# A change to a kernel

A Trainium2 kernel in raw Bass. Each change is traced through the code before it is run; then its result is given, and at the end why.

## The inputs

The reference program's inputs, by name, type and shape:

~~~text
L0_attn_x: float32 [2, 1024, 128]
L0_attn_W_qkv_v: float32 [32, 128]
L0_attn_W_qkv_u: float32 [384, 32]
L0_attn_W_o_v: float32 [32, 128]
L0_attn_W_o_u: float32 [128, 32]
L0_ffn_gate_w: float32 [128, 32]
L0_ffn_shared_gate_w: float32 [128, 256]
L0_ffn_shared_up_w: float32 [128, 256]
L0_ffn_shared_down_w: float32 [256, 128]
L0_ffn_routed_gate_w: float32 [32, 128, 256]
L0_ffn_routed_up_w: float32 [32, 128, 256]
L0_ffn_routed_down_w: float32 [32, 256, 128]
~~~

## The kernel

This version passes the check below. Parts that the changes do not touch are left out, as marked.

~~~python
from contextlib import ExitStack
import concourse.bass as bass
from concourse import mybir
F32 = mybir.dt.float32
BF16 = mybir.dt.bfloat16
I32 = mybir.dt.int32
U32 = mybir.dt.uint32
ALU = mybir.AluOpType
ACT = mybir.ActivationFunctionType
AX_X = mybir.AxisListType.X
P = 128
BANK = 512
TILES = 16
QUADS = TILES // 4
TOKENS = TILES * P
EXPERTS = 32
INNER = 256
WROW = 3 * INNER
PAGE = P // 2
TURNS = EXPERTS
SLOTS = 2 * TURNS * PAGE
assert (TOKENS - 1) // PAGE <= TURNS
ROW = P + 4
BLANKS = 4
BATCH_TILES = TILES // 2
# ... lines 26 to 32 left out
SEQ = 1024
GH = 4
GROUPS = 2 * HEADS // GH
UNITS = 2 * GROUPS
CHUNKS = SEQ // P
# ... lines 38 to 40 left out
STEPS = CHUNKS * GH
# ... lines 42 to 48 left out
SCALE = float(HD) ** -0.5
HEAD_OF_STEP = (2, 3, 0, 1)
GROUP_OF = [u // 2 for u in range(UNITS // 2)] + [STACKS + u % STACKS for u in range(UNITS // 2)]
HALF_OF = [u % 2 for u in range(UNITS // 2)] + [u // STACKS for u in range(UNITS // 2)]
# ... lines 53 to 59 stand in the diff
def blocks_beside(u, c):
    at = [MBLOCKS * (u + 1) + AHEAD + 2 * c + i for i in range(2)]
    return [j for j in at if j < MBLOCKS * UNITS]
# ... lines 63 to 68 left out
def bank_users():
    users, core, late = [(("m", 0), SCORE_BANKS[0])], 1, 0
    for u in range(UNITS):
        for c in range(CHUNKS):
# ... lines 73 to 79 left out
            if c == O_CHUNK and u:
                users.append((("o", u - 1), O_LATE if u == UNITS - 1 else SCORE_BANKS[core % 3]))
                core += 1
            if c == M_CHUNK and u + 1 < UNITS:
                users.append((("m", u + 1), M_LATE if u == UNITS - 2 else SCORE_BANKS[core % 3]))
                core += 1
    return users + [(("o", UNITS - 1), SCORE_BANKS[0])]
# ... lines 87 to 104 left out
def build(nc, x_in, w_qkv_v, w_qkv_ut, w_o_v, w_o_ut, gate_w, sh_gate, sh_up, sh_down, r_gate, r_up, r_down, out):
# ... lines 106 to 110 left out
    with ExitStack() as ctx:
# ... lines 112 to 120 left out
        bank = [pair[i // 2][:, i % 2 * BANK:(i % 2 + 1) * BANK] for i in range(4)]
        bank += [ctx.enter_context(nc.psum_tensor(f"bank{i}", [P, BANK], F32))[:, :] for i in range(4, 8)]
        w_exp = sb("w_exp", [P, EXPERTS * WROW])
        w_sh = sb("w_sh", [P, WROW])
        gate_sb = sb("gate_sb", [P, EXPERTS])
# ... lines 126 to 131 left out
        xres = sb("xres", [P, TILES, P])
        xn = sb("xn", [P, TILES, ROW])
        xnT = sb("xnT", [P, TOKENS])
        y_back = xnT[:, :].rearrange("p (t h) -> p t h", h=P)
        identf = sb("identf", [P, P])
        identb = sb("identb", [P, P], BF16)
        before = sb("before", [P, P], BF16)
        onesb = sb("onesb", [P, P], BF16)
# ... lines 140 to 142 left out
        slot_tile = sb("slot_tile", [P, 1])
        zeros = sb("zeros", [P, EXPERTS + 1])
        empty_row = sb("empty_row", [P, ROW])
        stats = sb("stats", [P, TILES, 6])
        mv = sb("mv", [P, TILES, 2])
        var = sb("var", [P, TILES])
        seed = sb("seed", [P, TILES], I32)
        rstd = sb("rstd", [P, TILES])
        newton = sb("newton", [P, TILES])
        shift = sb("shift", [P, TILES])
        top = sb("top", [P, TILES])
# ... lines 154 to 156 left out
        count_i = sb("count_i", [P, EXPERTS], I32)
        spare_to = sb("spare_to", [P, 2 * EXPERTS + 1])
        spare_at = sb("spare_at", [P, EXPERTS])
        first_slot = sb("first_slot", [P, TILES])
        base_e = sb("base_e", [P, EXPERTS])
        full_to = sb("full_to", [P, EXPERTS])
        count_2 = sb("count_2", [P, EXPERTS], I32)
        more_i = sb("more_i", [P, EXPERTS + 1], I32)
        spare_2 = sb("spare_2", [P, EXPERTS])
        base_2 = sb("base_2", [P, EXPERTS])
        below = sb("below", [P, 2 * EXPERTS])
        eid = sb("eid", [P, 1])
        eid_wrap = sb("eid_wrap", [P, 1])
# ... lines 170 to 186 left out
        by_tile = lambda a: a.rearrange("p (t e) -> p t e", e=EXPERTS)
        v_grp = [arena2[:, i] for i in range(2)]
        v_all = sb("v_all", [P, GROUPS, CHUNKS * GH * (HD + 1)])
        v_all5 = v_all[:, :, :].rearrange("p g (c h d) -> p g c h d", c=CHUNKS, h=GH)
# ... lines 191 to 194 left out
        hit = [by_tile(flat2[:, 0:512]), by_tile(late[0][:, 0:512])]
        cand = [by_tile(flat2[:, 512:1024]), by_tile(late[0][:, 512:1024])]
        place = [by_tile(flat2[:, 1024:1536]), by_tile(late[1][:, 0:512])]
        onehot = [flat2[:, 1536:1792].bitcast(BF16), late[1][:, 512:768].bitcast(BF16)]
# ... lines 199 to 214 left out
        rstd_ready = sem("rstd_ready")
        xn_ready = sem("xn_ready")
# ... lines 217 to 220 left out
        logits_ready = sem("logits_ready")
        top_ready = sem("top_ready")
        escore_ready = sem("escore_ready")
        onehot_ready = sem("onehot_ready")
        ranks_ready = sem("ranks_ready")
        eid_ready = sem("eid_ready")
        eid_row = sem("eid_row")
        woff_ready = sem("woff_ready")
        slots_ready = sem("slots_ready")
# ... lines 230 to 269 left out
        pv_done = sem("pv_done")
# ... lines 271 to 277 left out
        stored = sem("stored")
        xn_tile = lambda t: xn[:, t, 0:P]
        quad = lambda g: slice(4 * g, 4 * g + 4)
# ... lines 281 to 291 stand in the diff
        v_bank = lambda i: bank[(2, 3, 6, 7)[i]]
        values_src = lambda i: v_bank(i).rearrange("p (c g h d) -> p g c h d", c=4, g=HEADS // GH, h=GH)
        values_dst = lambda i, g: v_all5[:, i // 2 * GH + g, 4 * (i % 2):4 * (i % 2) + 4, :, 0:HD]
        block = ctx.enter_context(nc.Block())
        @block.sync
        def _(sp):
            for g in range(QUADS):
                sp.dma_start(xres[:, quad(g), :], quad_rows(x_rows, g)).then_inc(x_loaded[g], 16)
            for dst, src in ((gate_sb[:, :], gate_w), (w_sh[:, 0:INNER], sh_gate), (w_sh[:, INNER:2 * INNER], sh_up),
# ... lines 301 to 304 left out
            sp.dma_start(rows_dram[0].rearrange("(p j k) r -> p j (k r)", p=P, k=BLANKS),
                         blank_rows.unsqueeze(1).broadcast_to([P, SLOTS // P // BLANKS, BLANKS * ROW])).then_inc(prefilled[0], 16)
            w3 = w_exp[:, :].rearrange("p (e w) -> p e w", w=WROW)
# ... lines 308 to 313 left out
            def ffn(n):
                sp.wait_ge(scattered, 16 * TILES * (n + 1))
                def clear(j):
                    sp.dma_start(rows_dram[1][bass.ds(j * P, P), :], empty_row[:, :]).then_inc(prefilled[1], 16)
                def load(j, r):
                    at_least(sp, xeT_ps, n * TURNS + j - 3)
                    at_least(sp, ids_done, n * TURNS + j - 3)
                    sp.dma_start(xe[r][:, :], rows_dram[n].rearrange("(s q) r -> s q r", s=2)[:, bass.ds(j * PAGE, PAGE), :]).then_inc(xe_loaded[r], 16)
# ... lines 322 to 333 left out
                for g in range(QUADS):
                    sp.dma_start(y_back[:, quad(g), :], quad_rows(y_dram[n], g)).then_inc(y_loaded[g], 16)
            def attention():
# ... lines 337 to 347 left out
                def load_stacks(g):
                    r = g % STACKS
                    for a in range(2):
                        row = HALF * a
                        for part, n in enumerate(Q_OF_K):
                            rows = slice(row, row + n * HD)
# ... lines 354 to 358 left out
                            sp.dma_start(k_stack[r][rows, :, :].rearrange("p l t -> p (l t)"),
                                         k.unsqueeze(1).broadcast_to([HD, n, 2 * SEQ])).then_inc(stack_loaded[r], 16)
# ... lines 361 to 382 left out
                for u in range(1, UNITS):
                    load_m(u)
                    done = (u - 1) // 2
                    if u % 2 and 1 <= done <= STACKS:
                        sp.wait_ge(pv_done, CHUNKS * 2 * done)
# ... lines 388 to 391 left out
            for g in range(QUADS):
                sp.wait_ge(out_ready, g + 1)
                sp.dma_start(quad_rows(out_rows, g), xres[:, quad(g), :]).then_inc(stored, 16)
            sp.wait_ge(stored, 16 * QUADS)
        @block.gpsimd
        def _(pool):
            own = Tally(pool_own)
# ... lines 399 to 405 left out
            nc.gpsimd.memset(before[:, :], 1.0)
            nc.gpsimd.memset(onesb[:, :], 1.0)
            nc.gpsimd.memset(zeros[:, :], 0.0)
            nc.gpsimd.memset(spare_to[:, 0:1], 0.0)
            nc.gpsimd.iota(xn[:, :, P:ROW].bitcast(I32), pattern=[[BATCH_TILES * P, 2], [1, BATCH_TILES], [0, 4]],
                           base=0, channel_multiplier=BATCH_TILES)
            nc.gpsimd.iota(slot_tile_i[:, :], pattern=[[0, 1]], base=0, channel_multiplier=PAGE)
            w = own.done(nc.gpsimd.iota(iota_i[:, :], pattern=[[-1, EXPERTS]], base=EXPERTS, channel_multiplier=0))
# ... lines 414 to 417 left out
                                    base=0, pattern=[[-1, P]], channel_multiplier=1)
            nc.gpsimd.affine_select(out=before[:, :], in_=before[:, :], compare_op=ALU.is_gt, fill=0.0,
                                    base=0, pattern=[[1, P]], channel_multiplier=-1)
# ... lines 421 to 427 stand in the diff
                        w = own.done(nc.gpsimd.memset(k_stack[i][top:top + HALF // 2, :, :].bitcast(I32), TWO_BF16_ONES))
                        pool.wait_ge(pool_own, w)
                pool.sem_inc(stacks_cleared, 1)
            def ffn(n):
                pool.wait_ge(prefilled[n], 16 * (1, TURNS)[n])
                for t in range(TILES):
                    if t % 4 == 0:
                        pool.wait_ge(slots_ready, n * QUADS + t // 4 + 1)
# ... lines 436 to 441 stand in the diff
                    nc.gpsimd.indirect_dma_start(
                        y_dram[n], bass.IndirectOffsetOnAxis(slot_token[:, r:r + 1].bitcast(U32), 0),
                        yb[r % 4][:, :], None, bounds_check=TOKENS - 1, oob_is_err=False).then_inc(y_stored[r % 4], 16)
# ... lines 445 to 447 left out
            def attention():
                pool.wait_ge(xn_ready, QUADS + 1)
# ... lines 450 to 452 left out
                pool.wait_ge(pool_own, own.done(last))
                def values(u):
                    src = v_all[:, GROUP_OF[u], :].rearrange("p (c h d) -> p c h d", c=CHUNKS, h=GH)
                    nc.gpsimd.tensor_copy(v_grp[u % 2][:, :, :, 0:HD + 1], src).then_inc(vgrp_ready, 1)
                def m_parts(u):
# ... lines 458 to 462 left out
                    pool.wait_ge(pool_own, own.done(nc.gpsimd.tensor_tensor(mpart_of(0), zero, m, ALU.subtract)))
                    pool.wait_ge(pool_own, own.done(nc.gpsimd.tensor_tensor(rest, m, mpart_of(0), ALU.add)))
                    pool.wait_ge(pool_own, own.done(nc.gpsimd.tensor_tensor(mpart_of(1), zero, rest, ALU.subtract)))
                    pool.wait_ge(pool_own, own.done(nc.gpsimd.tensor_tensor(rest, rest, mpart_of(1), ALU.add)))
                    nc.gpsimd.tensor_tensor(mpart_of(2), zero, rest, ALU.subtract).then_inc(mparts_ready, 1)
                def rest(i):
                    pool.wait_ge(part0_sb, i + 1)
                    nc.gpsimd.tensor_tensor(rest_sb[i % 2], rest_sb[i % 2], part_sb[i % 4][:, 0, :],
                                            ALU.subtract).then_inc(rest_pool_ready, 1)
                def part2(i):
                    pool.wait_ge(part1_sb, i + 1)
                    nc.gpsimd.tensor_tensor(part_sb[i % 4][:, 2, :], rest_sb[i % 2], part_sb[i % 4][:, 1, :],
                                            ALU.subtract).then_inc(part2_sb, 1)
# ... lines 476 to 487 left out
                for u in range(1, UNITS):
                    m_parts(u)
# ... lines 490 to 496 stand in the diff
        @block.scalar
        def _(act):
            def xnT_out(use, g, b):
# ... lines 500 to 506 stand in the diff
                        nc.scalar.activation(xn_tile(t), xres[:, t, :], ACT.Identity, scale=rstd[:, t:t + 1],
                                             bias=shift[:, t:t + 1]).then_inc(xn_act_ready, 1)
                    if g > first:
                        xnT_out(use, g - 1, bank[(g - 1) % 2])
            def score_exp(k):
                first, last = TILES_OF[k]
                act.wait_ge(top_ready, k + 1)
                nc.scalar.activation(escore[:, first:last], top[:, first:last], ACT.Exp, scale=-1.0).then_inc(escore_ready, 1)
            def ffn(n):
                def sh_silu(i):
                    act.wait_ge(shg_ps, 8 * n + i + 1)
# ... lines 518 to 531 stand in the diff
                def x_out(j, r):
                    act.wait_ge(xeT_ps, base + j + 1)
                    at_least(act, gu_ps, base + j - 1)
# ... lines 535 to 560 left out
            def attention():
# ... lines 562 to 603 left out
                def yT_out(g):
                    act.wait_ge(yT_ps, g + 1)
                    nc.scalar.activation(xnT[:, g * BANK:(g + 1) * BANK], bank[1], ACT.Copy).then_inc(yT_ready, 1)
                def unit(u):
                    turns_left = UNITS - u
                    for c in range(CHUNKS):
                        for k in range(GH):
                            i = c * GH + k
                            act.wait_ge(score_ps, STEPS * u + i + 1)
                            at_least(act, pv_done, CHUNKS * u + c - 1)
                            nc.scalar.activation(prob[c % 2 * GH + head_of(u, c, k)], ring_bank("score", STEPS * u + i), ACT.Exp,
                                                 scale=SCALE).then_inc(prob_ready, 1)
                            if i == GH and u:
                                sums_out(u - 1)
# ... lines 618 to 624 stand in the diff
                    nc.scalar.activation(oT[:, :], bank[6], ACT.Copy).then_inc(oT_ready, 1)
                m_out(0)
                nc.scalar.activation(escore[:, :], top[:, :], ACT.Exp)
                for i in range(4):
                    act.wait_ge(parts_stored[i], 32 * part_stores(i))
                for u in range(UNITS):
                    unit(u)
                sums_out(UNITS - 1)
                nc.scalar.activation(escore[:, FIRST_TILES:TILES], top[:, FIRST_TILES:TILES], ACT.Silu)
# ... lines 634 to 638 left out
        def _(dve):
            own = Tally(dve_own)
            def after(ins):
                dve.wait_ge(dve_own, own.done(ins))
            def add_projection(g):
                rows = xres[:, quad(g), :]
                dve.wait_ge(proj_ps, g + 1)
                return nc.vector.tensor_tensor(rows, rows, bank[0].rearrange("p (t h) -> p t h", h=P), ALU.add)\
                    .then_inc(proj_added, 1)
            def statistics(first, last):
                for t in range(4 * first, 4 * last):
                    ins = nc.vector.bn_stats(stats[:, t, :], xres[:, t, :])
                after(ins)
                for t in range(4 * first, 4 * last):
                    ins = nc.vector.bn_aggr(mv[:, t, :], stats[:, t, :])
                after(ins)
            def inverse_std(first, last):
                tiles = slice(4 * first, 4 * last)
                v, r, h = var[:, tiles], rstd[:, tiles], newton[:, tiles]
                after(nc.vector.tensor_scalar(v, mv[:, tiles, 1], EPS, None, ALU.add))
                after(nc.vector.tensor_scalar(seed[:, tiles], v.bitcast(I32), 1, None, ALU.logical_shift_right))
                after(nc.vector.tensor_scalar(r.bitcast(I32), seed[:, tiles], -1.0, float(RSQRT_SEED), ALU.mult, ALU.add))
                for _ in range(NEWTON_STEPS):
                    after(nc.vector.scalar_tensor_tensor(out=h, in0=r, scalar=-0.5, in1=r, op0=ALU.mult, op1=ALU.mult))
                    after(nc.vector.tensor_tensor(h, h, v, ALU.mult))
                    after(nc.vector.scalar_tensor_tensor(out=r, in0=h, scalar=1.5, in1=r, op0=ALU.add, op1=ALU.mult))
            def rows(g, n):
                for t in range(4 * g, 4 * g + n):
                    ins = nc.vector.tensor_scalar(xn_tile(t), xres[:, t, :], mv[:, t, 0:1], rstd[:, t:t + 1],
                                                  ALU.subtract, ALU.mult)
                ins.then_inc(xn_ready, 1)
            def normalize(use, first=0, last=QUADS):
                if use:
                    for g in range(first, last):
                        x = xres[:, quad(g), :]
                        dve.wait_ge(y_loaded[g], 16 * ((use + 1) // 2))
                        ins = nc.vector.scalar_tensor_tensor(out=x, in0=y_back[:, quad(g), :], scalar=0.5, in1=x,
                                                             op0=ALU.mult, op1=ALU.add)
                        if use == 3:
                            ins.then_inc(out_ready, 1)
                    if use == 3:
                        return
# ... lines 681 to 687 stand in the diff
                tiles = slice(4 * first, 4 * last)
                nc.vector.scalar_tensor_tensor(out=shift[:, tiles], in0=mv[:, tiles, 0], scalar=-1.0, in1=rstd[:, tiles],
                                               op0=ALU.mult, op1=ALU.mult).then_inc(rstd_ready, 1)
                for g in range(first, last):
                    rows(g, 3)
            def sh_product(n, i):
                dve.wait_ge(shsilu_sb, 8 * n + i + 1)
                at_least(dve, shy_ps, 4 * n + i // 2 - 1)
                nc.vector.tensor_tensor(h_sh[i // 2 % 2][i % 2], sh_bank(n, i % 2, 1), silu_sb[i % 2], ALU.mult).then_inc(shh_sb, 1)
            def sh_add(n, q):
                dve.wait_ge(shy_ps, 4 * n + q + 1)
# ... lines 699 to 714 stand in the diff
                after(nc.vector.tensor_reduce(rtop[:, tiles], cand[n][:, tiles], AX_X, ALU.max))
                nc.vector.tensor_tensor(by_tile(onehot[n])[:, tiles], rev3, wide(rtop), ALU.is_equal).then_inc(onehot_ready, 1)
            def chances(k):
                tiles = slice(*TILES_OF[k])
                dve.wait_ge(escore_ready, k + 1)
                after(nc.vector.tensor_scalar(escore[:, tiles], escore[:, tiles], 1.0, None, ALU.add))
                after(nc.vector.reciprocal(score[:, tiles], escore[:, tiles]))
            def weigh_rows(k):
                first, last = TILES_OF[k]
                x = xn[:, first:last, 0:P]
                after(nc.vector.tensor_tensor(x, x, score[:, first:last].unsqueeze(2).broadcast_to([P, last - first, P]), ALU.mult))
                after(nc.vector.tensor_scalar(first_slot[:, first:last], rtop[:, first:last], float(-PAGE), float(SLOTS),
                                              ALU.mult, ALU.add))
            def spare_pages(k):
                after(nc.vector.tensor_scalar(spare_at[:, :], rev[:, :], float(PAGE), float(-SLOTS - PAGE), ALU.mult, ALU.add))
                dve.wait_ge(ranks_ready, k + 1)
                after(nc.vector.tensor_scalar(count_i[:, :], counts_at[k], -1.0, 0.0, ALU.add, ALU.max))
# ... lines 732 to 746 stand in the diff
                at, more = place[n][:, q], cand[n][:, q]
# ... lines 748 to 754 stand in the diff
                after(nc.vector.tensor_tensor(at, at, by_tile(onehot[n])[:, q], ALU.mult))
# ... lines 756 to 784 stand in the diff
                    add_projection(last)
                    dve.wait_ge(proj_added, QUADS)
                    statistics(last, QUADS)
                    sh_product(1, 1)
                    inverse_std(last, QUADS)
                    tiles = quad(last)
                    nc.vector.scalar_tensor_tensor(out=shift[:, tiles], in0=mv[:, tiles, 0], scalar=-1.0, in1=rstd[:, tiles],
                                                   op0=ALU.mult, op1=ALU.mult).then_inc(rstd_ready, 1)
# ... lines 793 to 803 stand in the diff
                dve.wait_ge(eid_row, n + 1)
                nc.vector.tensor_copy(woff[:, :], eid_row_at[n]).then_inc(woff_ready, 1)
                sh_product(n, 5)
                sh_add(n, 1)
                sh_product(n, 6)
                sh_product(n, 7)
# ... lines 810 to 816 left out
                def product(j, r):
# ... lines 818 to 820 left out
                    nc.vector.tensor_tensor(h_sb[r % 2].rearrange("p (c i) -> p i c", c=2), by_pair(bank[r % 2][:, INNER:2 * INNER]),
                                            by_pair(silu_sb[r % 2][:, 0:INNER]), ALU.mult).then_inc(h_done, 1)
# ... lines 823 to 842 left out
            def attention():
                normalize(1, 0, 2)
                for i in range(4):
                    dve.wait_ge(part0_sb, i + 1)
                    at_least(dve, part2_sb, i - 1)
                    nc.vector.tensor_tensor(rest_sb[i % 2], bank[4 + i % 4][:, :], part_sb[i % 4][:, 0, :],
                                            ALU.subtract).then_inc(rest_ready, 1)
# ... lines 850 to 856 left out
                normalize(1, 2, 4)
                def row_max(j):
# ... lines 859 to 862 left out
                    nc.vector.tensor_reduce(rowmax[u % 2][:, m:m + 1], pair[j % 2][:, :], AX_X, ALU.max).then_inc(smax_read, 1)
                def store_norm(u):
# ... lines 865 to 870 left out
                    nc.vector.tensor_tensor(dst, o[:, :, :, 0:HD], rden[:, :, :].unsqueeze(3).broadcast_to([P, 4, GH, HD]),
                                            ALU.mult).then_inc(o_normed, 1)
                def unit(u):
                    for c in range(CHUNKS):
                        blocks = blocks_beside(u, c)
                        for j in blocks:
                            row_max(j)
                        if c == O_CHUNK and 0 < u < UNITS - 1:
# ... lines 879 to 885 left out
                for u in range(UNITS):
                    unit(u)
                def yT_out(g):
                    dve.wait_ge(yT_ps, g + 1)
                    nc.vector.tensor_copy(xnT[:, g * BANK:(g + 1) * BANK], bank[1]).then_inc(yT_ready, 1)
                def xnT_out(g):
                    dve.wait_ge(xnT_ps, 2 * QUADS + g + 1)
                    nc.vector.tensor_copy(xnT[:, g * BANK:(g + 1) * BANK], bank[1]).then_inc(xnT_ready, 1)
# ... lines 894 to 899 left out
                inverse_std(0, QUADS - 1)
                for g in range(QUADS - 1):
                    rows(g, 4)
# ... lines 903 to 920 stand in the diff
            normalize(3)
        @block.tensor
        def _(pe):
            pe.wait_ge(consts_ready, 2)
            def transpose_rows(use, g, b):
                pe.wait_ge(xn_ready, use * QUADS + g + 1)
                if use < 2:
                    pe.wait_ge(xn_act_ready, use * QUADS + g + 1)
# ... lines 929 to 932 left out
                ins.then_inc(xnT_ps, 1)
            def logits(n, g):
                if n == 0 and g == 0:
                    pe.wait_ge(small_loaded, 16 * 8)
                pe.wait_ge(xnT_ready, 2 * n * QUADS + g + 1)
# ... lines 938 to 967 stand in the diff
                pe.wait_ge(smax_read, UNITS * MBLOCKS)
                at_least(pe, yT_ready, g)
# ... lines 970 to 974 left out
            def project_out(g):
                pe.wait_ge(yT_ready, g + 1)
                at_least(pe, proj_added, g)
                if g == QUADS - 1:
                    pe.wait_ge(slots_ready, 2 * QUADS - 1)
                for t in range(4):
                    at = (4 * g + t) * P
                    ins = nc.tensor.matmul(bank[0][:, t * P:(t + 1) * P], xnT[:, at:at + P], w_out[:, :], start=True, stop=True)
                ins.then_inc(proj_ps, 1)
            def ffn(n):
                def sh_up(i, parts=(0, 1)):
                    q, c = i // 2, i % 2
                    for part in parts:
                        if part == 0:
                            at_least(pe, shh_sb, 8 * n + i - 1)
                        ins = nc.tensor.matmul(sh_bank(n, c, part), w_sh[:, part * INNER + c * P:part * INNER + (c + 1) * P],
                                               xnT[:, q * BANK:(q + 1) * BANK], start=True, stop=True)
                        if part == 1:
                            ins.then_inc(shg_ps, 1)
                def sh_down(q, first=0, last=4):
                    pe.wait_ge(shh_sb, 8 * n + 2 * q + 2)
                    at_least(pe, shy_added, 4 * n + q)
                    for t in range(first, last):
# ... lines 998 to 1002 left out
                def page_owners():
                    pe.wait_ge(eid_ready, n + 1)
                    nc.tensor.matmul(eid_row_at[n], eid[:, :], identf[:, :], start=True, stop=True).then_inc(eid_row, 1)
                if n == 0:
                    for g in range(QUADS):
                        at_least(pe, xnT_ready, g - 1)
                        transpose_rows(0, g, bank[g % 2])
# ... lines 1010 to 1024 stand in the diff
                    out_transpose(last)
                    sh_up(0, (1,))
# ... lines 1027 to 1040 stand in the diff
                sh_down(1)
                sh_up(6)
                sh_up(7)
# ... lines 1044 to 1050 left out
                def weights_of(j, count):
                    _, starts = nc.values_load_multi_w_load_instructions(
                        woff[0:1, bass.ds(j, count)], engines=(mybir.EngineType.PE,), min_val=0, max_val=(EXPERTS - 1) * WROW,
                        skip_runtime_bounds_check_because="VectorE takes the minimum of the expert's number and the last one's")
                    return starts
                def gate_up(j, r, e):
                    pe.wait_ge(xeT_sb, base + j + 1)
                    at_least(pe, h_done, base + j - 1)
                    nc.tensor.matmul(bank[r % 2][0:PAGE, :], xeT[r % 2][:, 0:PAGE], w_exp[:, bass.ds(e, 2 * INNER)],
                                     start=True, stop=True)
                    nc.tensor.matmul(bank[r % 2][PAGE:P, :], xeT[r % 2][:, PAGE:P], w_exp[:, j * WROW:j * WROW + 2 * INNER],
# ... lines 1062 to 1068 left out
                def down(j, r, e):
                    pe.wait_ge(hT_done, base + j + 1)
                    at_least(pe, y_done, base + j - 1)
                    for c in range(2):
                        at = 2 * INNER + c * P
                        nc.tensor.matmul(bank[(4, 7)[r % 2]][0:PAGE, 0:P], hT_sb[r % 2][:, c * P:c * P + PAGE],
                                         w_exp[:, bass.ds(e + at, P)], start=(c == 0), stop=(c == 1))
                        ins = nc.tensor.matmul(bank[(4, 7)[r % 2]][PAGE:P, 0:P], hT_sb[r % 2][:, c * P + PAGE:(c + 1) * P],
                                               w_exp[:, j * WROW + at:j * WROW + at + P], start=(c == 0), stop=(c == 1))
# ... lines 1078 to 1095 left out
                for first in range(8, TURNS, 8):
                    e = weights_of(first - 4, 12)
                    for i in range(8):
                        turn(first + i - 1, e[i], e[i + 4])
# ... lines 1100 to 1103 left out
            def attention():
# ... lines 1105 to 1111 left out
                def project_qk(i):
# ... lines 1113 to 1115 left out
                    nc.tensor.matmul(bank[4 + i % 4][:, :], w_qkv[:, qk * P:(qk + 1) * P],
                                     xnT[:, (2 * b + half) * BANK:(2 * b + half + 1) * BANK], start=True, stop=True).then_inc(qk_ps, 1)
                def project_v(i):
                    for c in range(4):
                        t = 4 * i + c
                        ins = nc.tensor.matmul(v_bank(i)[:, c * P:(c + 1) * P], xnT[:, t * P:(t + 1) * P],
# ... lines 1122 to 1133 left out
                def bank_free(kind, i):
                    if USER_BEFORE[kind, i] is None:
                        if kind == "o":
                            pe.wait_ge(proj_added, QUADS - 1)
                        elif BANK_OF[kind, i] in (M_LATE, LATE_BANKS[3]):
                            pe.wait_ge(smax_read, UNITS * MBLOCKS)
# ... lines 1140 to 1147 left out
                def max_scores(j, part):
                    u, (h, t) = j // MBLOCKS, max_block(j % MBLOCKS)
                    g, half, a, l = GROUP_OF[u], HALF_OF[u], h // 2, h % 2
                    rows, r = slice(HALF * a, HALF * a + QK_ROWS), g % STACKS
# ... lines 1152 to 1159 left out
                def scores(u, c, k):
                    h, r, half = head_of(u, c, k), GROUP_OF[u] % STACKS, HALF_OF[u]
                    a, l = h // 2, h % 2
                    rows = slice(HALF * a, HALF * a + QK_ROWS + M_ROWS)
# ... lines 1164 to 1167 left out
                def weigh(u, c, w):
                    cols = slice(w * WEIGHED, (w + 1) * WEIGHED)
# ... lines 1170 to 1173 left out
                    for h in range(GH):
                        ins = nc.tensor.matmul(bank[6][32 * h:32 * (h + 1), cols], v_grp[u % 2][:, c, h, :],
                                               prob[c % 2 * GH + h][:, cols], start=(c == 0 and w == 0),
                                               stop=(c == CHUNKS - 1 and w == PARTS - 1))
                    if w == PARTS - 1:
                        ins.then_inc(pv_done, 1)
# ... lines 1180 to 1189 left out
                def next_norm(g):
# ... lines 1191 to 1193 left out
                def next_logits(g):
                    pe.wait_ge(mT_ready, UNITS)
                    logits(1, g)
# ... lines 1197 to 1203 stand in the diff
                    for c in range(CHUNKS):
                        blocks = blocks_beside(u, c)
                        weighed = (u, c - 1) if c else (u - 1, CHUNKS - 1)
                        for w in range(PARTS):
                            for part in range(2):
                                for j in blocks[w:w + 1]:
# ... lines 1210 to 1218 left out
                        if c == M_CHUNK and u + 1 < UNITS:
                            m_transpose(u + 1)
                        for work, quad_done in beside.get((UNITS - u, c), ()):
# ... lines 1222 to 1234 left out
                for u in range(UNITS):
                    unit(u)
                for w in range(PARTS):
                    weigh(UNITS - 1, CHUNKS - 1, w)
                o_transpose(UNITS - 1)
# ... lines 1240 to 1261 left out
~~~

## The check

Each version is built for the chip and then run in the instruction-level simulator with its race detector on. The run must end, and the outputs must be finite and agree with the reference within bounds. A version can fail by a data race, a semaphore race, a deadlock, NaN or inf, wrong values, a read of memory that it has not written, or a refusal by the build. The simulator fills memory that was never written with NaN and refuses most reads of bytes that still belong to an earlier tile.

## Change 1, to the kernel above

~~~diff
--- before.py
+++ after.py
@@ -53,7 +53,7 @@
 QUAD_OF = [2 * (g // STACKS) + half for g, half in zip(GROUP_OF, HALF_OF)]
 UNITS_BEFORE = [max(u for u in range(UNITS) if QUAD_OF[u] == g) + 1 for g in range(QUADS)]
 FIRST_TILES = 4 * (QUADS - 1)
-TILES_OF = ((0, TILES), (0, FIRST_TILES), (FIRST_TILES, TILES))
+TILES_OF = ((0, TILES // 2), (TILES // 2, TILES), (0, FIRST_TILES), (FIRST_TILES, TILES))
 def max_block(s):
     low_high, pair_of_tile, tile = s % 2, s // 2 % 2, s // 4
     return 2 * low_high + pair_of_tile, tile
@@ -281,11 +281,11 @@
         part_stores = lambda i: 1 if i // 2 % 2 else 3
         sh_bank = lambda n, c, part: bank[(((0, 1), (5, 6)), ((5, 7), (6, 4)))[n][c][part]]
         shy_bank = (bank[7], bank[0])
-        eid_row_at = (bank[4][0:1, P:2 * P], bank[3][0:1, 2 * P:3 * P])
-        ranks_bank = (bank[3], bank[0], bank[3])
-        ranks_at = [ranks_bank[k][:, 0:EXPERTS * (last - first)] for k, (first, last) in enumerate(TILES_OF)]
-        counts_at = (bank[4][:, 0:EXPERTS], bank[0][:, FIRST_TILES * EXPERTS:(FIRST_TILES + 1) * EXPERTS],
-                     bank[3][:, 4 * EXPERTS:5 * EXPERTS])
+        eid_row_at = (bank[3][0:1, 2 * P:3 * P], bank[3][0:1, 2 * P:3 * P])
+        ranks_area = (bank[3], bank[4][:, P:], bank[0], bank[3])
+        ranks_at = [ranks_area[k][:, 0:EXPERTS * (last - first)] for k, (first, last) in enumerate(TILES_OF)]
+        counts_at = [bank[4][:, 0:EXPERTS]] + [ranks_area[k][:, EXPERTS * (last - first):EXPERTS * (last - first + 1)]
+                                              for k, (first, last) in enumerate(TILES_OF) if k]
         ring_bank = lambda kind, i: bank[BANK_OF[kind, i]]
         m_of_heads = lambda a: a.rearrange("p (a j) -> p a j", a=2)
         mpart_of = lambda c: mpart[:, 0:3 * MBLOCKS].rearrange("p (a c j) -> p a c j", a=2, c=3)[:, :, c, :]
@@ -421,7 +421,6 @@
             nc.gpsimd.tensor_copy(slot_tile[:, :], slot_tile_i[:, :])
             nc.gpsimd.tensor_copy(rev[:, :], iota_i[:, :]).then_inc(consts_ready, 1)
             def clear_stacks():
-                pool.wait_ge(xn_ready, QUADS)
                 pool.wait_ge(pool_own, own.done(nc.gpsimd.memset(v_all[:, :, :], 1.0)))
                 for i in range(STACKS):
                     for top in (HALF // 2, HALF + HALF // 2):
@@ -436,6 +435,8 @@
                     nc.gpsimd.indirect_dma_start(
                         rows_dram[n], bass.IndirectOffsetOnAxis(slot_i[:, t:t + 1].bitcast(U32), 0),
                         xn[:, t, :], None).then_inc(scattered, 16)
+                if n == 0:
+                    clear_stacks()
                 def store(j, r):
                     pool.wait_ge(y_done, n * TURNS + j + 1)
                     pool.sem_inc(stores_begun, 1)
@@ -490,7 +491,6 @@
                     if u + 1 < UNITS:
                         pool.wait_ge(pv_done, CHUNKS * u)
                         values(u + 1)
-            clear_stacks()
             ffn(0)
             attention()
             ffn(1)
@@ -500,7 +500,7 @@
                 act.wait_ge(xnT_ps, use * QUADS + g + 1)
                 nc.scalar.activation(xnT[:, g * BANK:(g + 1) * BANK], b, ACT.Copy).then_inc(xnT_ready, 1)
             def transposed(use, first=0, last=QUADS):
-                act.wait_ge(rstd_ready, (1, 2 + first // 2, 4)[use])
+                act.wait_ge(rstd_ready, (1 + first // 2, 3 + first // 2, 5)[use])
                 for g in range(first, last + 1):
                     if g < last:
                         t = 4 * g + 3
@@ -518,14 +518,16 @@
                     at_least(act, shh_sb, 8 * n + i - 1)
                     nc.scalar.activation(silu_sb[i % 2], sh_bank(n, i % 2, 0), ACT.Silu).then_inc(shsilu_sb, 1)
                 if n == 0:
-                    transposed(0)
+                    transposed(0, 0, 2)
+                    transposed(0, 2, 4)
                     score_exp(0)
+                    score_exp(1)
                 else:
                     for i in range(3):
                         sh_silu(i)
                     transposed(2, QUADS - 1)
                     sh_silu(3)
-                    score_exp(2)
+                    score_exp(3)
                 for i in range(4 * n, 2 * QUADS):
                     sh_silu(i)
                 base = n * TURNS
@@ -618,7 +620,7 @@
                             if i == GH * M_CHUNK + 3 and turns_left > 1:
                                 m_out(u + 1)
                             if turns_left == 1 and i == 27:
-                                score_exp(1)
+                                score_exp(2)
                 def sums_out(u):
                     act.wait_ge(pv_done, CHUNKS * (u + 1))
                     at_least(act, o_ps, u)
@@ -681,7 +683,7 @@
                     after(ins)
                     statistics(first, last)
                 else:
-                    for g in range(QUADS):
+                    for g in range(first, last):
                         dve.wait_ge(x_loaded[g], 16)
                         statistics(g, g + 1)
                 inverse_std(first, last)
@@ -699,16 +701,18 @@
                 nc.vector.scalar_tensor_tensor(out=xres[:, quad(q), :], in0=shy_bank[n].rearrange("p (t h) -> p t h", h=P),
                                                scalar=0.5, in1=xres[:, quad(q), :], op0=ALU.mult, op1=ALU.add)\
                     .then_inc(shy_added, 1)
+            def tops(k):
+                tiles = slice(*TILES_OF[k])
+                if k == 2:
+                    dve.wait_ge(pv_done, CHUNKS * (UNITS - 2))
+                dve.wait_ge(logits_ready, k + 1)
+                nc.vector.tensor_reduce(top[:, tiles], by_tile(bank[2])[:, tiles], AX_X, ALU.max).then_inc(top_ready, 1)
             def choose(k):
                 first, last = TILES_OF[k]
-                n, tiles, count = min(k, 1), slice(first, last), last - first
+                n, tiles, count = k // 2, slice(first, last), last - first
                 logits = by_tile(bank[2])[:, tiles]
                 wide = lambda a: a[:, tiles].unsqueeze(2).broadcast_to([P, count, EXPERTS])
                 rev3 = rev[:, :].unsqueeze(1).broadcast_to([P, count, EXPERTS])
-                if k == 1:
-                    dve.wait_ge(pv_done, CHUNKS * (UNITS - 2))
-                dve.wait_ge(logits_ready, k + 1)
-                nc.vector.tensor_reduce(top[:, tiles], logits, AX_X, ALU.max).then_inc(top_ready, 1)
                 dve.wait_ge(top_ready, k + 1)
                 after(nc.vector.tensor_tensor(hit[n][:, tiles], logits, wide(top), ALU.is_equal))
                 after(nc.vector.tensor_tensor(cand[n][:, tiles], hit[n][:, tiles], rev3, ALU.mult))
@@ -732,15 +736,20 @@
                 after(nc.vector.tensor_scalar(count_i[:, :], count_i[:, :], 6, 6, ALU.logical_shift_right, ALU.logical_shift_left))
                 after(nc.vector.tensor_tensor_scan(spare_to[:, 1:EXPERTS + 1], count_i[:, :], zeros[:, 0:EXPERTS], 0.0, ALU.add, ALU.add))
                 after(nc.vector.tensor_tensor(base_e[:, :], spare_to[:, 0:EXPERTS], spare_at[:, :], ALU.add))
-            def more_pages():
-                dve.wait_ge(ranks_ready, 3)
-                after(nc.vector.tensor_scalar(count_2[:, :], counts_at[2], -1.0, 0.0, ALU.add, ALU.max))
+            def used_pages():
+                nc.vector.tensor_scalar(full_to[:, :], count_i[:, :], float(PAGE), None, ALU.add)
+                nc.vector.tensor_copy(more_i[:, 0:1], spare_to[:, EXPERTS:EXPERTS + 1])
+                after(nc.vector.tensor_tensor(spare_2[:, :], spare_at[:, :], count_i[:, :], ALU.subtract))
+                after(nc.vector.tensor_tensor(spare_2[:, :], spare_2[:, :], base_e[:, :], ALU.subtract))
+            def more_pages(k):
+                dve.wait_ge(ranks_ready, k + 1)
+                after(nc.vector.tensor_scalar(count_2[:, :], counts_at[k], -1.0, 0.0, ALU.add, ALU.max))
                 after(nc.vector.tensor_scalar(count_2[:, :], count_2[:, :], 6, 6, ALU.logical_shift_right, ALU.logical_shift_left))
                 after(nc.vector.tensor_tensor(more_i[:, 1:EXPERTS + 1], count_2[:, :], count_i[:, :], ALU.subtract))
                 after(nc.vector.tensor_tensor_scan(spare_to[:, EXPERTS:2 * EXPERTS + 1], more_i[:, :], zeros[:, :], 0.0, ALU.add, ALU.add))
                 after(nc.vector.tensor_tensor(base_2[:, :], spare_to[:, EXPERTS:2 * EXPERTS], spare_2[:, :], ALU.add))
             def place_quad(k, g):
-                n, q = min(k, 1), quad(g)
+                n, q = k // 2, quad(g)
                 first, _ = TILES_OF[k]
                 wide = lambda a: a[:, :].unsqueeze(1).broadcast_to([P, 4, EXPERTS])
                 ranks = by_tile(ranks_at[k])[:, 4 * g - first:4 * g - first + 4]
@@ -748,7 +757,7 @@
                 after(nc.vector.scalar_tensor_tensor(out=at, in0=ranks, scalar=float(PAGE), in1=wide(base_e),
                                                      op0=ALU.is_ge, op1=ALU.mult))
                 after(nc.vector.tensor_tensor(at, ranks, at, ALU.add))
-                if k == 2:
+                if k % 2:
                     after(nc.vector.tensor_tensor(more, ranks, wide(full_to), ALU.is_ge))
                     after(nc.vector.tensor_tensor(more, more, wide(base_2), ALU.mult))
                     after(nc.vector.tensor_tensor(at, at, more, ALU.add))
@@ -756,29 +765,37 @@
                 after(nc.vector.tensor_reduce(slot_f[:, q], at, AX_X, ALU.add))
                 nc.vector.tensor_tensor(slot_i[:, q], slot_f[:, q], first_slot[:, q], ALU.add).then_inc(slots_ready, 1)
             def page_owners(n):
-                regions = (n + 1) * EXPERTS
-                after(nc.vector.tensor_scalar(below[:, 0:regions], spare_to[:, 1:regions + 1], slot_tile[:, 0:1], None, ALU.is_le))
-                after(nc.vector.tensor_reduce(eid[:, :], below[:, 0:regions], AX_X, ALU.add))
-                ins = nc.vector.tensor_scalar(eid[:, :], eid[:, :], float(regions - 1), float(WROW), ALU.min, ALU.mult)
-                if n:
-                    after(ins)
-                    after(nc.vector.tensor_scalar(eid_wrap[:, :], eid[:, :], float(EXPERTS * WROW), float(-EXPERTS * WROW),
-                                                  ALU.is_ge, ALU.mult))
-                    ins = nc.vector.tensor_tensor(eid[:, :], eid[:, :], eid_wrap[:, :], ALU.add)
-                ins.then_inc(eid_ready, 1)
+                regions = 2 * EXPERTS
+                after(nc.vector.tensor_scalar(below[:, :], spare_to[:, 1:regions + 1], slot_tile[:, 0:1], None, ALU.is_le))
+                after(nc.vector.tensor_reduce(eid[:, :], below[:, :], AX_X, ALU.add))
+                after(nc.vector.tensor_scalar(eid[:, :], eid[:, :], float(regions - 1), float(WROW), ALU.min, ALU.mult))
+                after(nc.vector.tensor_scalar(eid_wrap[:, :], eid[:, :], float(EXPERTS * WROW), float(-EXPERTS * WROW),
+                                              ALU.is_ge, ALU.mult))
+                nc.vector.tensor_tensor(eid[:, :], eid[:, :], eid_wrap[:, :], ALU.add).then_inc(eid_ready, 1)
             def ffn(n):
                 dve.wait_ge(consts_ready, 2)
                 if n == 0:
-                    normalize(0)
+                    normalize(0, 0, 2)
+                    normalize(0, 2, 4)
+                    tops(0)
                     choose(0)
                     chances(0)
+                    weigh_rows(0)
+                    tops(1)
+                    spare_pages(0)
+                    place_quad(0, 0)
+                    place_quad(0, 1)
                     sh_product(0, 0)
-                    weigh_rows(0)
-                    spare_pages(0)
-                    for g in range(QUADS):
-                        place_quad(0, g)
-                        if g < 3:
-                            sh_product(0, g + 1)
+                    used_pages()
+                    choose(1)
+                    chances(1)
+                    weigh_rows(1)
+                    sh_product(0, 1)
+                    more_pages(1)
+                    place_quad(1, 2)
+                    sh_product(0, 2)
+                    place_quad(1, 3)
+                    sh_product(0, 3)
                 else:
                     last = QUADS - 1
                     sh_product(1, 0)
@@ -793,11 +810,12 @@
                     rows(last, 3)
                     sh_product(1, 2)
                     sh_product(1, 3)
-                    choose(2)
-                    chances(2)
-                    weigh_rows(2)
-                    more_pages()
-                    place_quad(2, last)
+                    tops(3)
+                    choose(3)
+                    chances(3)
+                    weigh_rows(3)
+                    more_pages(3)
+                    place_quad(3, last)
                 page_owners(n)
                 sh_add(n, 0)
                 sh_product(n, 4)
@@ -903,18 +921,16 @@
                 store_norm(UNITS - 2)
                 for g in range(QUADS - 1):
                     xnT_out(g)
-                choose(1)
-                chances(1)
-                weigh_rows(1)
-                spare_pages(1)
-                place_quad(1, 0)
+                tops(2)
+                choose(2)
+                chances(2)
+                weigh_rows(2)
+                spare_pages(2)
+                place_quad(2, 0)
                 store_norm(UNITS - 1)
-                place_quad(1, 1)
-                place_quad(1, 2)
-                nc.vector.tensor_scalar(full_to[:, :], count_i[:, :], float(PAGE), None, ALU.add)
-                nc.vector.tensor_copy(more_i[:, 0:1], spare_to[:, EXPERTS:EXPERTS + 1])
-                after(nc.vector.tensor_tensor(spare_2[:, :], spare_at[:, :], count_i[:, :], ALU.subtract))
-                after(nc.vector.tensor_tensor(spare_2[:, :], spare_2[:, :], base_e[:, :], ALU.subtract))
+                place_quad(2, 1)
+                place_quad(2, 2)
+                used_pages()
             ffn(0)
             attention()
             ffn(1)
@@ -938,30 +954,33 @@
                 for t in range(4 * g, 4 * g + 4):
                     ins = nc.tensor.matmul(bank[2][:, t * EXPERTS:(t + 1) * EXPERTS], xnT[:, t * P:(t + 1) * P], gate_sb[:, :],
                                            start=True, stop=True)
-                if g >= QUADS - 1 - n:
+                if 4 * g + 4 in (TILES_OF[2 * n][1], TILES):
                     ins.then_inc(logits_ready, 1)
             def ranks(k):
                 first, last = TILES_OF[k]
-                hot, own = onehot[min(k, 1)], ranks_at[k]
+                hot, behind = onehot[k // 2], k % 2
                 here = hot[:, first * EXPERTS:last * EXPERTS]
                 pe.wait_ge(onehot_ready, k + 1)
-                if k == 1:
+                if k == 2:
                     pe.wait_ge(o_normed, UNITS - 1)
-                if k < 2:
+                if not behind:
                     for t in range(last):
                         nc.tensor.matmul(counts_at[k], onesb[:, :], hot[:, t * EXPERTS:(t + 1) * EXPERTS],
                                          start=(t == 0), stop=(t == last - 1))
-                nc.tensor.matmul(own, before[:, :], here, start=(k < 2), stop=False)
-                blocks = last - first + (k == 2)
+                nc.tensor.matmul(ranks_at[k], before[:, :], here, start=not behind, stop=False)
+                blocks = last - first + behind
                 for d in range(1, blocks):
-                    ins = nc.tensor.matmul(ranks_bank[k][:, d * EXPERTS:blocks * EXPERTS], onesb[:, :], here[:, 0:(blocks - d) * EXPERTS],
+                    ins = nc.tensor.matmul(ranks_area[k][:, d * EXPERTS:blocks * EXPERTS], onesb[:, :], here[:, 0:(blocks - d) * EXPERTS],
                                            start=False, stop=(d == blocks - 1))
                 ins.then_inc(ranks_ready, 1)
-            def ranks_behind():
-                pe.wait_ge(slots_ready, 2 * QUADS - 1)
-                for t in range(FIRST_TILES):
-                    hot = onehot[1][:, t * EXPERTS:(t + 1) * EXPERTS].unsqueeze(1).broadcast_to([P, 5, EXPERTS])
-                    nc.tensor.matmul(bank[3][:, 0:5 * EXPERTS].rearrange("p (b e) -> p b e", e=EXPERTS), onesb[:, :], hot,
+            def ranks_behind(k):
+                first, last = TILES_OF[k]
+                blocks = last - first + 1
+                if k == 3:
+                    pe.wait_ge(slots_ready, 2 * QUADS - 1)
+                for t in range(first):
+                    hot = onehot[k // 2][:, t * EXPERTS:(t + 1) * EXPERTS].unsqueeze(1).broadcast_to([P, blocks, EXPERTS])
+                    nc.tensor.matmul(ranks_area[k][:, 0:blocks * EXPERTS].rearrange("p (b e) -> p b e", e=EXPERTS), onesb[:, :], hot,
                                      start=(t == 0), stop=False)
             def out_transpose(g):
                 pe.wait_ge(o_normed, UNITS_BEFORE[g])
@@ -1010,15 +1029,17 @@
                         if g:
                             logits(0, g - 1)
                     logits(0, QUADS - 1)
+                    ranks(0)
                     sh_up(0)
-                    ranks(0)
+                    ranks_behind(1)
                     sh_up(1)
+                    ranks(1)
                     sh_up(2)
                     sh_up(3)
                     sh_down(0)
-                    page_owners()
                     sh_up(4)
                     sh_up(5)
+                    page_owners()
                 else:
                     last = QUADS - 1
                     sh_up(0, (0,))
@@ -1027,14 +1048,14 @@
                     project_out(last)
                     sh_up(1)
                     sh_up(2)
-                    ranks_behind()
+                    ranks_behind(3)
                     sh_up(3)
                     transpose_rows(2, last, bank[1])
                     pe.wait_ge(proj_added, QUADS)
                     sh_down(0, 0, 2)
                     logits(1, last)
                     sh_down(0, 2, 4)
-                    ranks(2)
+                    ranks(3)
                     sh_up(4)
                     sh_up(5)
                     page_owners()
@@ -1197,7 +1218,7 @@
                 beside = {(2, 4): [(out_transpose, 0)], (2, 5): [(project_out, 0), (out_transpose, 1)],
                           (2, 6): [(project_out, 1), (out_transpose, 2)], (2, 7): [(project_out, 2)],
                           (1, 2): [(next_norm, 0)], (1, 3): [(next_logits, 0), (next_norm, 1)],
-                          (1, 4): [(next_logits, 1), (next_norm, 2)], (1, 5): [(next_logits, 2)], (1, 7): [(ranks, 1)]}
+                          (1, 4): [(next_logits, 1), (next_norm, 2)], (1, 5): [(next_logits, 2)], (1, 7): [(ranks, 2)]}
                 def unit(u):
                     pe.wait_ge(vgrp_ready, u + 1)
                     pe.wait_ge(m_loaded[u % 2], 32 * (u // 2 + 1))
~~~

### Trace

1. The hunks, in order.
 - `TILES_OF` gains an entry: (0,8), (8,16), (0,12), (12,16).
 - `eid_row_at[0]` moves to bank 3. `ranks_area` is banks 3, 4 (from column 128), 0, 3. `counts_at[0]` stays in bank 4, columns 0:32, and `counts_at[1]` is bank 4, columns 384:416.
 - `clear_stacks` loses its `xn_ready` wait and runs after the first scatters.
 - ScalarE: new `rstd_ready` thresholds, `transposed(0)` in two halves, and an extra `score_exp`.
 - VectorE: `normalize(0)` in halves; `tops` split out of `choose`; `used_pages`; `more_pages(k)`; `page_owners` always over 64 regions; a new order in `ffn(0)`, and new names in attention's tail.
 - TensorE: `logits_ready` increments, `ranks`, `ranks_behind(k)`, and a new order in `ffn(0)`.

2. Do the renumbered semaphores agree? `rstd_ready` rises at normalize(0,0,2) to 1, (0,2,4) to 2, attention's two calls to 3 and 4, and ffn(1) to 5. ScalarE waits `(1 + first // 2, 3 + first // 2, 5)`, giving 1, 2, 3, 4, 5. `logits_ready`: n=0 increments when 4g+4 is 8 or 16, so g=1 gives 1 and g=3 gives 2. n=1 increments at 12 and 16, giving 3 and 4. `tops(k)` waits k+1, which matches. `onehot_ready`, `top_ready`, `escore_ready` and `ranks_ready` each rise once per k. `slots_ready` still rises once per quad in order, and 7 still means `place_quad(2, 2)` is done.

3. Does the new order deadlock in `ffn(0)`? ScalarE does `score_exp(0)`, `score_exp(1)`, then `sh_silu(0)`. `score_exp(1)` needs `top_ready` 2, and VectorE issues `tops(1)` before `sh_product(0, 0)`. TensorE: `ranks(0)` needs `choose(0)`; `sh_up(0)` feeds `sh_product(0,0)`; `sh_up(1)` precedes `ranks(1)`, which needs `choose(1)`, reached after `sh_product(0,0)`. `sh_product(0,1)` needs only `sh_up(1)`. `more_pages(1)` needs `ranks(1)`, which follows `choose(1)`. `sh_up(5)` needs `shh_sb` 4, set by `sh_product(0,3)`; then TensorE's `page_owners` meets `eid_ready`. VectorE's `sh_add(0,0)` needs `sh_down(0)`, already issued. No cycle in the printed lines.

4. Are the rank sums right? `ranks_behind(1)`: `blocks` = 9, 288 columns, t = 0..7, with `start=(t == 0)` over columns 128:416 of bank 4. The Trainium skill's PSUM page says such a start clears bits of the whole bank but not data, so `counts_at[0]` keeps its values. `ranks(1)` starts nothing, and adds `before` over 256 columns, then d=1 writes 32:288 from 256 columns of `here`, and d=8 writes 256:288 from 32. The last block collects all 16 tiles. For k=3, `blocks` = 5 and `first` = 12, as the old code had. The values hold.

5. Is every new read written first? `used_pages()` precedes `more_pages(1)`, so `full_to`, `more_i[:, 0:1]` and `spare_2` exist. `spare_to` columns 33:65 come from the second scan before `page_owners(0)` reads 1:65. `choose(1)` fills `hit`, `cand` and `onehot` for tiles 8:16. Nothing is unwritten.

6. Does the moved `clear_stacks` lose an ordering? The removed wait is `xn_ready` at 4. It now follows `slots_ready` waits up to 4, which lie behind all `rows` calls. The memsets previously could run anywhere after `xn_ready`, a larger window. `stacks_cleared` still rises before `attention`. The pool stays in front of `store`, with nothing waiting backwards in the printed lines.

7. Does `weigh_rows(0)` overwrite xn rows still to be transposed? It touches tiles 0:8. It follows `logits_ready` 1, whose matmul waited for `xnT_ready` 2, after the transposes of quads 0 and 1. Tiles 8:16 are weighed after `logits_ready` 2. Closed.

8. Bank 2 now has a reader while the writer continues. Earlier, n=0 incremented `logits_ready` only at g=3. Now TensorE runs transpose 2, `logits(0,1)` (`logits_ready` = 1), transpose 3, `logits(0,2)`, `logits(0,3)`. VectorE finishes `normalize(0, 2, 4)`, passes `dve.wait_ge(logits_ready, k + 1)` at 1, and reads bank 2 columns 0:256 in `tops(0)`; `choose(0)` reads the same columns for `hit`. Is `logits(0,2)`, which writes columns 256:384 of bank 2, ordered against these reads? It waits only `xnT_ready` 3, which comes from ScalarE after transpose 2. `logits(0,3)` waits `xnT_ready` 4, which does not involve `tops` or `choose`. ScalarE's `score_exp(0)` comes after `transposed(0, 2, 4)`, so it holds back nothing either. The columns differ, but bank and all four partition quadrants are the same. The Trainium skill's PSUM page states that a TensorE write and a VectorE read of one bank and quadrant collide even at disjoint columns, and that a guard must be by bank. The two are unordered, and close in time: VectorE reaches `tops(0)` as the last quads are being transposed and multiplied.

9. Bank 4 shows the same pattern. `ranks(0)` raises `ranks_ready` to 1; VectorE's `spare_pages(0)` then reads `counts_at[0]`, bank 4 columns 0:32. TensorE goes on with `sh_up(0)` (its guard `at_least(pe, shh_sb, -1)` is no obstacle) and `ranks_behind(1)`, which writes bank 4 columns 128:416. Its only guard is `if k == 3`, so k=1 waits for nothing. Before that read, VectorE may still be finishing `chances(0)`, `weigh_rows(0)` and `tops(1)`, so the eight matmuls may come before, during or after it. `ranks(1)` itself is safe: it waits `onehot_ready` 2, behind `spare_pages(0)`.

10. Bank 3 for n=0: `ranks(0)` writes 0:256, `place_quad(0, ...)` reads it, and the owners' row at 256:384 is written after `eid_ready`, behind those reads. Its later users in the turn loop are partly left out. In attention's tail, `used_pages` and the k=2 names match the old k=1 code.

11. Weighing: counts, sums, initialisation and progress hold. What stands out is two places where TensorE writes a bank that VectorE reads with no wait between them: bank 2 in `tops(0)`/`choose(0)` against `logits(0,2)` and `logits(0,3)`, met first, and bank 4 in `spare_pages(0)` against `ranks_behind(1)`. The bytes are disjoint, so the values would be right if only byte overlap were judged; that is the remaining chance of a pass. The forecast is a PSUM bank conflict, first on bank 2.

Verdict before the run: it fails with a data race (chance of passing: 30 in 100).

### Result

The version failed with a data race.

~~~text
PsumBankConflict: PSUM bank conflict (core 0): DVE READ(pair1) and the earlier PE WRITE(pair1) both use PSUM bank 2, partitions 0-31, and nothing orders them: the earlier instruction is PE instruction #28 and engine DVE is only synchronized with PE instructions through #20.
Prior Instruction I-5306 :  PE Matmult out=[dt.float32@pair1_set+352:[[1024, 128], [1, 32]]] in=[dt.float32@gate_sb_set:[[32, 128], [1, 32]], dt.float32@xnT_set+1408:[[2048, 128], [1, 128]]] start_tensor_calc=True stop_tensor_calc=True tile_size=(128, 128) tile_position=(0, 0) 
Current Instruction I-3368 : DVE TensorReduce wait:S[logits_ready]>=1 out=[dt.float32@top_set:[[16, 128], [1, 8]]] in=[dt.float32@pair1_set:[[1024, 128], [32, 8], [1, 32]]] op=AluOpType.max axis=AxisListType.X  update:S[top_ready]++1
~~~

## Trying a fix

Step 8 found it: DVE I-3368, `tops(0)`, reads bank 2; PE #28, I-5306, at +352 is tile 11 in `logits(0, 2)`. DVE knows PE only through #20. `logits(0, 2)` must wait for `choose(0)`. Step 9's bank 4 conflict goes by keeping `counts_at[0]` beside its ranks.

~~~diff
--- before.py
+++ after.py
@@ -285,6 +285,6 @@
         ranks_area = (bank[3], bank[4][:, P:], bank[0], bank[3])
         ranks_at = [ranks_area[k][:, 0:EXPERTS * (last - first)] for k, (first, last) in enumerate(TILES_OF)]
-        counts_at = [bank[4][:, 0:EXPERTS]] + [ranks_area[k][:, EXPERTS * (last - first):EXPERTS * (last - first + 1)]
-                                              for k, (first, last) in enumerate(TILES_OF) if k]
+        counts_at = [ranks_area[k][:, EXPERTS * (last - first):EXPERTS * (last - first + 1)]
+                     for k, (first, last) in enumerate(TILES_OF)]
         ring_bank = lambda kind, i: bank[BANK_OF[kind, i]]
         m_of_heads = lambda a: a.rearrange("p (a j) -> p a j", a=2)
@@ -951,4 +951,6 @@
                 if n == 0 and g == 0:
                     pe.wait_ge(small_loaded, 16 * 8)
+                if n == 0 and 4 * g == TILES_OF[0][1]:
+                    pe.wait_ge(onehot_ready, 1)
                 pe.wait_ge(xnT_ready, 2 * n * QUADS + g + 1)
                 for t in range(4 * g, 4 * g + 4):
~~~

`onehot_ready` 1 follows both bank 2 reads of `choose(0)` and `tops(0)`; `logits(0, 1)`, the last TensorE work that `choose(0)` needs, precedes the new wait, so no cycle appears. Bank 3 columns 256:288 hold finished counts, as k=2 does in bank 0, and the owners' row comes after their read. The remaining risk is the owners' row in bank 3 against left-out turn lines, and the moved `clear_stacks`. Chance of passing: 77 in 100.

The patched version passed the check.

The pass confirms that both edits together leave no conflict the check reports; neither was run alone, and the patched version was not run on a chip. The patch cures the fault. It gives up the overlap of `logits(0, 2)` and `logits(0, 3)` with `tops(0)` and `choose(0)`, but keeps the early choice. A wait for `logits_ready` 2 in `tops(0)` would also order bank 2, at the price of that early start.

## Why change 1 failed

The deciding rule, in the Trainium skill's PSUM page, is by bank and quadrant, even for disjoint columns. The passing kernel was protected because `if g >= QUADS - 1 - n` raised the semaphore for n = 0 only after quad 3, when TensorE had no logits left to write. By that page an overlap on a chip raises `PSUM_COLLISION` and mostly spoils the read.

The trace in hindsight. The forecast was right, and step 8 decided it.

Step 3 is false in "`sh_product(0,1)` needs only `sh_up(1)`": `sh_product` waits `shsilu_sb` 2, so ScalarE's `sh_silu(1)` stands between. Its no-cycle finding is unhurt.

Step 9's second conflict was never reported: the check stopped at bank 2, and no run tested bank 4 alone, so it rests on the printed code. The patched version removes it as well: `counts_at[0]` is now in bank 3, so `spare_pages(0)` no longer reads the bank that `ranks_behind(1)` writes.

The result settles step 11's doubt whether disjoint bytes would be let through: they are not. Step 6 is also false in calling the old window larger: `clear_stacks` used to finish before the scatters, and so before the loads that wait for `scattered`, while now it can run beside those loads. The patched version keeps the new place and passes, so this is not the fault. Steps 6 and 10 leaned on left-out lines.

To carry over. When a completion semaphore is raised earlier so that a reader can start on part of a PSUM bank, check whether TensorE still has writes to that bank, in the quadrants that are read, which nothing holds back until the read is done; disjoint columns give no protection.
